# A change to a kernel

A Trainium2 kernel in raw Bass for eight cores. Each change is traced through the code before it is run; then its result is given, and at the end why.

## The inputs

From the reference program:

~~~python
kernel_name = 'mk_conv_seq_d4_conv_nchw384_r4_48164e'
~~~

The reference program's inputs, by name, type and shape, before any split over the cores:

~~~text
x: float32 [16, 96, 16, 16]
L0_conv_norm1_w: float32 [96]
L0_conv_norm2_w: float32 [96]
L0_conv_w_qkv: float32 [96, 288]
L0_conv_b_qkv: float32 [288]
L0_conv_w_proj: float32 [96, 96]
L0_conv_b_proj: float32 [96]
L0_conv_w_mlp1: float32 [96, 384]
L0_conv_b_mlp1: float32 [384]
L0_conv_w_mlp2: float32 [384, 96]
L0_conv_b_mlp2: float32 [96]
L1_conv_weight: float32 [96, 1, 3, 3]
L1_conv_bias: float32 [96]
L2_conv_W1: float32 [8, 96]
L2_conv_W2_1: float32 [8, 12]
L2_conv_W2_2: float32 [8]
L2_conv_W3: float32 [8, 96]
L2_conv_Wfc: float32 [96, 24]
L3_conv_g1: float32 [96]
L3_conv_b1: float32 [96]
L3_conv_Wc: float32 [96, 16, 3, 3]
L3_conv_g2: float32 [96]
L3_conv_b2: float32 [96]
L3_conv_w_fc1: float32 [96, 384]
L3_conv_b_fc1: float32 [384]
L3_conv_w_fc2: float32 [384, 96]
L3_conv_b_fc2: float32 [96]
~~~

## The kernel

This version passes the check below. Parts that the changes do not touch are left out, as marked.

~~~python
from contextlib import ExitStack
import numpy as np
import concourse.bass as bass
from concourse import mybir
F32 = mybir.dt.float32
F32R = mybir.dt.float32r
I32 = mybir.dt.int32
ALU = mybir.AluOpType
ACT = mybir.ActivationFunctionType
AX = mybir.AxisListType
CORES = 8
BATCH, DIM, SIDE = 16, 96, 16
IMGS = BATCH // CORES
PIX = SIDE * SIDE
HEADS, WIN, SHIFT = 8, 8, 4
HD = DIM // HEADS
WTOK = WIN * WIN
WSIDE = SIDE // WIN
NWIN = WSIDE * WSIDE
HPAIRS = HEADS // 2
DVE_KEYS, ACT_KEYS = (4, 1), (1, 3)
HROWS = 32
OUTR = HPAIRS * HROWS
HID = 4 * DIM
MT = HID // 128
GROUPS = 6
GC = DIM // GROUPS
ITERS = 25
EPS = 1e-6
LN_EPS = 1e-5
TINY = 2.0 ** -60
INV_EPS = float(np.float32(1.0) / np.float32(EPS))
RANK = 8
GROWS = 32
PAIRS = GROUPS // 2
PCH = 2 * GC
SLOTS = 4
HALF = SLOTS * GC
BLK = SIDE // 2
OUTER = BLK + 1
PADW = SIDE + 2
BCOL = BLK * BLK
OCOL = OUTER * OUTER
PIXELS = [(r, c) for r in range(2) for c in range(2)]
NEAR = [(dy, dx) for dy in range(2) for dx in range(2)]
FACTOR_GROUPS = ((0, 1), (2, 3), (4, 5))
RATIO_GROUPS = ((0, 2), (1, 3), (4, 5))
FACTOR_PLACE = {g: (c, h) for c, pair in enumerate(FACTOR_GROUPS) for h, g in enumerate(pair)}
RATIO_PLACE = {g: (c, h) for c, pair in enumerate(RATIO_GROUPS) for h, g in enumerate(pair)}
FOUR, TWO = slice(0, 2), slice(2, 3)
PARTS = (FOUR, TWO)
PART_GROUPS = ((0, 1, 2, 3), (4, 5))
SCALE = float(HD) ** -0.5
UNROLL = ((0, SHIFT, SIDE - SHIFT), (SIDE - SHIFT, 0, SHIFT))
FIX = 2.0 ** -16
BOUND = 2.0 ** 15
WMIN = 2.0 ** -14
SQRT2 = float(np.float32(np.sqrt(2.0)))
LN_EXP_SET, SIGMOID_SET, GELU_SET = 6, 2, 10
V_N1, V_N2, V_BQ, V_BK, V_BV, V_BPROJ, V_BM2, V_L1B, V_G2, V_B2, V_BF2, V_W21 = range(12)
V_L1W = 12
V_W1 = V_L1W + 9
V_W3 = V_W1 + GROWS
V_BM1 = V_W3 + GROWS
V_BF1 = V_BM1 + MT
V_G1 = V_BF1 + MT
V_B1 = V_G1 + 1
V_HM = V_B1 + 1
V_PM = V_HM + GROWS
V_GS = V_PM + PAIRS
V_N = V_GS + 1
C_ID = 0
C_SLOT = C_ID + 128
C_RECROW = C_SLOT + 2 * PCH
C_RECCOL = C_RECROW + 128
C_COLMASK = C_RECCOL + 128
C_PLACE = C_COLMASK + PAIRS * GC
C_PLACEONE = C_PLACE + GC + GROUPS * PCH
C_BACK = C_PLACEONE + 3 * GC
C_HEADS = C_BACK + SLOTS * PCH
C_CENTRE = C_HEADS + HROWS
C_N = C_CENTRE + DIM
def shape_constants():
# ... lines 84 to 94 left out
    q = np.arange(2 * PCH)
    c[:, C_SLOT:C_SLOT + 2 * PCH] = slot[:, None] == q[None, :] // GC
    factor_chunk, factor_half = np.array([FACTOR_PLACE[g] for g in k // GC]).T
    ratio_chunk, ratio_half = np.array([RATIO_PLACE[g] for g in k // GC]).T
    c[0:DIM, C_RECROW:C_RECROW + 128] = (factor_half[:, None] == half) & (k[:, None] % GC == chan)
    c[0:DIM, C_RECCOL:C_RECCOL + 128] = ratio_half[:, None] == half
    q = np.arange(PAIRS * GC)
    c[0:DIM, C_COLMASK:C_COLMASK + PAIRS * GC] = (ratio_chunk[:, None] == q // GC) & (k[:, None] % GC == q % GC)
    for g in range(GROUPS):
        c[g * GC:g * GC + GC, C_PLACE + GC + g * PCH:C_PLACE + GC + g * PCH + GC] = np.eye(GC)
    c[0:DIM, C_PLACEONE + GC:C_PLACEONE + 2 * GC] = 1.0
    for s in range(SLOTS):
        c[:, C_BACK + s * PCH:C_BACK + s * PCH + PCH] = (slot[:, None] == s) & (half[:, None] * GC + chan[:, None] == np.arange(PCH))
    row = np.arange(HROWS)
    c[:, C_HEADS:C_HEADS + HROWS] = (p[:, None] // WTOK == row[None, :] // HD) | (row[None, :] >= 2 * HD)
    return v, c
def program(nc, t):
    ctx = ExitStack()
    with ctx:
        def sb(name, shape, dt=F32):
            return ctx.enter_context(nc.sbuf_tensor(name, shape, dt))
        image = [ctx.enter_context(nc.psum_tensor(f"image{j}", [128, PAIRS, 512], F32)) for j in range(IMGS)]
        bank = [image[i // PAIRS][:, i % PAIRS] for i in range(IMGS * PAIRS)]
        bank += [ctx.enter_context(nc.psum_tensor(f"sums{j}", [128, 512], F32))[:, :] for j in range(IMGS)]
# ... lines 119 to 122 left out
        w96 = sb("w96", [DIM, 2 * HID])
        w128 = sb("w128", [128, 2 * MT + 1, DIM])
        wfc = sb("wfc", [3 * GROWS, DIM])
        wm1, wf1 = w96[:, 0:HID], w96[:, HID:2 * HID]
        wm2, wf2, wproj = w128[:, 0:MT], w128[:, MT:2 * MT], w128[:, 2 * MT]
        ident = con[:, C_ID:C_ID + 128]
        slot_ones = con[:, C_SLOT:C_SLOT + 2 * PCH]
        head_ones = con[:, C_HEADS:C_HEADS + HROWS]
# ... lines 131 to 134 left out
        def place(g, c):
            at = C_PLACE + GC + g * PCH - c * GC
            return con[0:DIM, at:at + PCH]
        def place_sum(c):
            at = C_PLACEONE + GC - c * GC
            return con[0:DIM, at:at + PCH]
        def back(s):
            return con[:, C_BACK + s * PCH:C_BACK + s * PCH + PCH]
        def v(col, n=1, rows=DIM):
            return vec[0:rows, col:col + n]
        xw = sb("xw", [DIM, IMGS, PIX])
        x = sb("x", [DIM, IMGS, PIX])
# ... lines 147 to 158 left out
        ao = sb("ao", [OUTR, IMGS, PIX])
        hid = sb("hid", [128, IMGS, MT, PIX])
        x1 = sb("x1", [DIM, IMGS, PIX])
        qi = sb("qi", [DIM, IMGS, PIX], I32)
        qg = sb("qg", [DIM, IMGS, SIDE, SIDE])
# ... lines 164 to 198 left out
        yn = sb("yn", [DIM, IMGS, PIX])
        bf1 = sb("bf1", [128, MT])
        hid2 = sb("hid2", [128, IMGS, MT, PIX])
        out_t = sb("out_t", [DIM, IMGS, PIX])
        names = """ld_xw ld_x ld_vec ld_wqkv ld_wrow ld_con ld_w96 ld_w128 ld_wfc out_done mean_made vb_zero xq_zero tap w_tot
            ld_band
            a_sq a_var a_ln a_rs a_xn w_fold w_inv w_sums w_rec w_abs w_norm m1_fold
            b_qk b_kn b_qn b_v b_q b_kh b_kb b_ka b_kp b_va b_s b_mx b_sub b_exp b_pt b_pta b_ptd b_sums b_ln b_rs b_o b_ao b_pb b_pbs b_pr b_h
            c_sq c_var c_ln c_rs c_xn d_f1 d_g d_f2 d_x1 d_clip d_int d_gt d_qn d_hi d_lo diag_made
            f_c f_y f_pool g_mm g_cmb g_log g_lgs f_s
            h_c h_zc h_sq h_sq_act h_var h_ln h_rs h_g h_xm h_sum h_put h_s1 h_s1r h_nx h_init rec0 r0
            j_back j_z2 j_c j_sq j_var j_ln j_rs j_yn j_zb k_bias k_bf k_fold k_f1 k_g k_f2 k_out""".split()
        names += [f"{n}{j}" for j in range(IMGS) for n in """rec_four rec_two ln_four ln_two y_four y_two tu_four tu_two
            nu_four nu_two cv_four cv_two hp_four hp_two hsum lns hrec hn_four hn_two""".split()]
        S = {n: ctx.enter_context(nc.semaphore(n)) for n in names}
        block = ctx.enter_context(nc.Block())
        def tokens(w):
            return slice(w * WTOK, w * WTOK + WTOK)
        def full(a):
            return a[tuple(slice(None) for _ in a.shape)]
        def made_values(j, e):
            return bank[VAL[j]][64 * e:64 * e + 64, 0:NWIN * DIM // 2].rearrange("p (w g s) -> p w g s", w=NWIN, g=HPAIRS)
        def own_values(j, e):
            return vb[64 * e:64 * e + 64, j].rearrange("p w (g s) -> p w g s", g=HPAIRS)[:, :, :, e * HD:e * HD + HD]
        def pixels(tile, j):
            return tile[:, j].rearrange("p r c -> p (r c)")
        def half_parts(h):
            return slice(h * HALF, h * HALF + HALF)
        def parity(tile, j, row, col):
            return tile[:, j].rearrange("p (i r k c) -> p i r k c", r=2, k=BLK, c=2)[:, :, row, :, col]
        def outer(cols, dy, dx):
            return cols.rearrange("p (i k) -> p i k", i=OUTER)[:, dy:dy + BLK, dx:dx + BLK]
        def square(cols):
            return cols.rearrange("p (i k) -> p i k", i=BLK)
        def recon_of(j, chunks):
            return image[j][:, chunks, 0:OCOL]
        def corr_of(j, chunks):
            return image[j][:, chunks, 0:BCOL]
        QK, VAL, SCORE, PROB, OUT, SUMS, PROJ, WTOT = (0, 1), (2, 3), (4, 5, 6, 7), (0, 1, 2, 3), (4, 6), (5, 7), (0, 1), 6
        VAR_A, VAR_C = (6, 7), (0, 2)
        F1, F2 = ((1, 3, 4), (6, 7, 0)), (5, 6)
        TAPS, GATE, BIAS = (5, 4), 7, 5
        LN1, PUT, PUT_SUM = (3, 4), (5, 6), (7, 3)
        SUM = (6, 7)
        BACK, LN2 = (0, 3), (1, 4)
        K1, K2 = ((2, 0, 6), (5, 3, 7)), (1, 4)
        sums = [bank[SUM[j]][:, 0:BCOL] for j in range(IMGS)]
        def sums_over(j, chunks):
            return sums[j].unsqueeze(1).to_broadcast([128, chunks.stop - chunks.start, BCOL])
        def load_functions(act, which):
            act.add_instruction(mybir.InstLoadActFuncSet(act_func_set_id=which, name=nc.get_next_instruction_name(),
                                                         engine=mybir.EngineType.Activation))
        @block.sync
        def _(sp):
            def load(dst, src):
                sp.dma_start(full(dst), full(t[src])).then_inc(S["ld_" + src], 16)
            load(xw, "xw")
            load(vec, "vec")
            sp.wait_ge(S["ld_xw"], 16)
            sp.wait_ge(S["ld_wqkv"], 16)
            sp.wait_ge(S["ld_vec"], 16)
            load(wrow, "wrow")
            load(con, "con")
            load(band, "band")
            load(w128, "w128")
            load(x, "x")
            load(w96, "w96")
            load(wfc, "wfc")
            for j in range(IMGS):
                sp.wait_ge(S["k_out"], j + 1)
                sp.dma_start(t["out"][:, j], out_t[:, j]).then_inc(S["out_done"], 16)
            sp.wait_ge(S["out_done"], 32)
        @block.gpsimd
        def _(pool):
            nc.gpsimd.memset(vb[:, :, :, :], 0.0).then_inc(S["vb_zero"], 1)
            for tile in (xq_high, xq_low):
# ... lines 275 to 277 left out
            for j in range(IMGS):
                pool.wait_ge(S["b_kn"], j + 1)
                for h in range(DVE_KEYS[j] + ACT_KEYS[j], HEADS):
                    nc.gpsimd.tensor_scalar(kb[:, j, h, :], ks[:, j, :], v(V_BK), v(V_HM + h), ALU.add, ALU.mult).then_inc(S["b_kp"], 1)
            pool.wait_ge(S["ld_con"], 16)
            pool.wait_ge(S["w_inv"], 1)
            nc.gpsimd.tensor_scalar(wcol[:, :], col_mask, wsum[:, 1:2], 0.0, ALU.mult, ALU.add).then_inc(S["w_sums"], 1)
            nc.gpsimd.tensor_scalar(wpair[:, :], v(V_PM, PAIRS), wsum[:, 1:2], 0.0, ALU.mult, ALU.add).then_inc(S["w_sums"], 1)
            pool.wait_ge(S["w_rec"], 1)
            for c in range(PAIRS):
                pool.wait_ge(S["w_abs"], 2 * c + 2)
                w_in = band[:, 1, c].rearrange("p n o -> p (n o)")
                at = PAIRS * GC + c
                nc.gpsimd.tensor_scalar(w_in, w_in, wrec[:, at:at + 1], 0.0, ALU.mult, ALU.add).then_inc(S["w_norm"], 1)
                w_out = band[:, 0, c].rearrange("p n (s o) -> p (n s) o", o=GC)
                nc.gpsimd.tensor_tensor(w_out, w_out, wrec[:, c * GC:c * GC + GC].unsqueeze(1)
                                        .to_broadcast([128, len(NEAR) * SLOTS, GC]), ALU.mult).then_inc(S["w_norm"], 1)
        @block.scalar
        def _(act):
            act.dma_start(full(wqkv), full(t["wqkv"])).then_inc(S["ld_wqkv"], 16)
            load_functions(act, LN_EXP_SET)
            def log_exp(y_out, src, bias, scale, logs, done, n):
                nc.scalar.activation(y_out, src, ACT.Ln, bias=bias).then_inc(S[logs], 1)
                act.wait_ge(S[logs], n)
                nc.scalar.activation(y_out, y_out, ACT.Exp, scale=scale).then_inc(S[done], 1)
# ... lines 303 to 306 left out
            def queries(j):
                act.wait_ge(S["b_qn"], j + 1)
                nc.scalar.activation(qs[:, j, :], qs[:, j, :], ACT.Identity, bias=v(V_BQ)).then_inc(S["b_q"], 1)
            def keys(j):
                act.wait_ge(S["b_kn"], j + 1)
                for h in range(DVE_KEYS[j], DVE_KEYS[j] + ACT_KEYS[j]):
                    nc.scalar.activation(kb[:, j, h, :], ks[:, j, :], ACT.Identity, scale=v(V_HM + h), bias=bk_heads[:, h:h + 1]
                                         ).then_inc(S["b_ka"], 1)
# ... lines 315 to 318 left out
            def exps(k):
                act.wait_ge(S["b_sub"], k + 1)
                nc.scalar.activation(sx[:, k], sx[:, k], ACT.Exp, scale=SCALE).then_inc(S["b_exp"], 1)
            def transposed(k):
                act.wait_ge(S["b_pt"], k + 1)
                nc.scalar.copy(pt[:, k].rearrange("p h n -> p (h n)"), bank[PROB[k]][:, :]).then_inc(S["b_pta"], 1)
            def values(j):
                act.wait_ge(S["b_v"], j + 1)
                for e in range(2):
                    nc.scalar.copy(own_values(j, e), made_values(j, e)).then_inc(S["b_va"], 1)
            def reciprocal_sums(j):
                act.wait_ge(S["b_sums"], j + 1)
                log_exp(rsum[:, j, :], bank[SUMS[j]][0:OUTR, 0:PIX], 0.0, -1.0, "b_ln", "b_rs", j + 1)
# ... lines 332 to 343 left out
            for j in range(IMGS):
                act.wait_ge(S["b_h"], j + 1)
                nc.scalar.square(sq[:, j, :], x[:, j, :]).then_inc(S["c_sq"], 1)
            for j in range(IMGS):
# ... lines 348 to 350 left out
            for j in range(IMGS):
                for m in range(MT):
                    act.wait_ge(S["d_f1"], j * MT + m + 1)
                    nc.scalar.activation(hid[:, j, m, :], bank[F1[j][m]][:, 0:PIX], ACT.Gelu, bias=v(V_BM1 + m, 1, 128)
                                         ).then_inc(S["d_g"], 1)
            load_functions(act, SIGMOID_SET)
            def high(j):
                act.wait_ge(S["d_qn"], (j + 1) * 4)
                act.wait_ge(S["xq_zero"], 2)
                nc.scalar.mul(xq_high[:, j, 1:1 + SIDE, 1:1 + SIDE], qn[:, j], FIX).then_inc(S["d_hi"], 1)
            high(0)
            high(1)
            def convolved(j):
                act.wait_ge(S["f_c"], j + 1)
                nc.scalar.activation(y[:, j], bank[TAPS[j]][0:DIM, 0:PIX], ACT.Identity,
                                     bias=l1b[:, 3:4], accum_out=pooled[:, 0, j:j + 1]).then_inc(S["f_y"], 1)
            def gated(j):
                act.wait_ge(S["g_lgs"], j + 1)
                nc.scalar.activation(zs[:, j], y[:, j], ACT.Sigmoid, bias=lgs[:, j:j + 1]
                                     ).then_inc(S["f_s"], 1)
# ... lines 371 to 380 left out
            def seed(i, j, part):
                chunks, tag = PARTS[part], ("four", "two")[part] + str(j)
                act.wait_ge(S["rec_" + tag], i)
                nc.scalar.activation(ry[:, j, chunks], recon_of(j, chunks), ACT.Ln, bias=TINY).then_inc(S["ln_" + tag], 1)
                act.wait_ge(S["ln_" + tag], i)
                nc.scalar.activation(ry[:, j, chunks], ry[:, j, chunks], ACT.Exp, scale=-1.0).then_inc(S["y_" + tag], 1)
            def inverse_sums(i, j):
                act.wait_ge(S[f"hsum{j}"], i + 1)
                nc.scalar.activation(sums[j], sums[j], ACT.Ln, bias=TINY).then_inc(S[f"lns{j}"], 1)
                act.wait_ge(S[f"lns{j}"], i + 1)
                nc.scalar.activation(sums[j], sums[j], ACT.Exp, scale=-1.0).then_inc(S[f"hrec{j}"], 1)
# ... lines 392 to 400 left out
            def centred_square(h):
                act.wait_ge(S["j_c"], h + 1)
                nc.scalar.square(sq2[:, h, :], bank[LN2[h]][0:DIM, 0:PIX]).then_inc(S["j_sq"], 1)
            def log_variance(h):
                act.wait_ge(S["j_var"], h + 1)
                nc.scalar.activation(sq2[:, h, :], bank[LN2[h]][0:DIM, PIX:2 * PIX], ACT.Ln, bias=LN_EPS).then_inc(S["j_ln"], 1)
            def inverse_deviation(h):
                act.wait_ge(S["j_ln"], h + 1)
                nc.scalar.activation(sq2[:, h, :], sq2[:, h, :], ACT.Exp, scale=-0.5).then_inc(S["j_rs"], 1)
# ... lines 410 to 416 left out
            for h in range(2):
                for m in range(MT):
                    act.wait_ge(S["k_f1"], h * MT + m + 1)
                    nc.scalar.activation(hid2[:, h, m, :], bank[K1[h][m]][:, 0:PIX], ACT.Gelu, bias=bf1[:, m:m + 1]
                                         ).then_inc(S["k_g"], 1)
        @block.vector
        def _(dve):
            link_sem = ctx.enter_context(nc.semaphore("dve_link"))
            count = [0]
            def link(ins):
                count[0] += 1
                ins.then_inc(link_sem, 1)
                dve.wait_ge(link_sem, count[0])
# ... lines 430 to 434 left out
            dve.wait_ge(S["ld_wqkv"], 16)
            nc.vector.tensor_scalar(wqkv[:, :], wqkv[:, :], v(V_N1), None, ALU.mult).then_inc(S["w_fold"], 1)
            dve.wait_ge(S["ld_wrow"], 16)
            link(nc.vector.scalar_tensor_tensor(out=wabs[:, :], in0=wrow[:, :], scalar=-1.0, in1=wrow[:, :], op0=ALU.mult, op1=ALU.max))
            link(nc.vector.tensor_reduce(wsum[:, 0:1], wabs[:, :], AX.X, ALU.add))
            link(nc.vector.tensor_scalar(wsum[:, 0:1], wsum[:, 0:1], EPS, None, ALU.max))
            nc.vector.reciprocal(wsum[:, 1:2], wsum[:, 0:1]).then_inc(S["w_inv"], 1)
            nc.vector.tensor_scalar(bk_heads[:, :], v(V_HM, HEADS), v(V_BK), None, ALU.mult).then_inc(S["b_kh"], 1)
            def scaled(j):
                dve.wait_ge(S["a_rs"], j + 1)
                dve.wait_ge(S["b_qk"], j + 1)
                for tile, at, done in ((ks, PIX, "b_kn"), (qs, 0, "b_qn")):
                    nc.vector.tensor_tensor(tile[:, j, :], bank[QK[j]][0:DIM, at:at + PIX], sq[:, j, :], ALU.mult).then_inc(S[done], 1)
            def keys(j):
                dve.wait_ge(S["b_kn"], j + 1)
                for h in range(DVE_KEYS[j]):
                    ins = nc.vector.tensor_scalar(kb[:, j, h, :], ks[:, j, :], v(V_BK), v(V_HM + h), ALU.add, ALU.mult)
                ins.then_inc(S["b_kb"], 1)
            def for_values(j):
                nc.vector.tensor_tensor(xn[:, j, :], xw[:, j, :], sq[:, j, :], ALU.mult).then_inc(S["a_xn"], 1)
# ... lines 455 to 460 left out
            def maxima(k):
                s3 = bank[SCORE[k]][:, :].rearrange("p (h n) -> p h n", h=HEADS)
                dve.wait_ge(S["b_s"], k + 1)
                nc.vector.tensor_reduce(mx[:, k, :], s3, AX.X, ALU.max).then_inc(S["b_mx"], 1)
                dve.wait_ge(S["b_mx"], k + 1)
                nc.vector.tensor_tensor(sx[:, k], s3, mx[:, k, :].unsqueeze(2).to_broadcast([128, HEADS, WTOK]),
                                        ALU.subtract).then_inc(S["b_sub"], 1)
# ... lines 468 to 471 left out
            def transposed(k):
                dve.wait_ge(S["b_pt"], k + 1)
                nc.vector.tensor_copy(pt[:, k].rearrange("p h n -> p (h n)"), bank[PROB[k]][:, :]).then_inc(S["b_ptd"], 1)
# ... lines 475 to 477 left out
            def absolute_weights(c, m):
                w = band[:, m, c].rearrange("p n o -> p (n o)").bitcast(I32)
                nc.vector.tensor_scalar(w, w, 0x7FFFFFFF, None, ALU.bitwise_and).then_inc(S["w_abs"], 1)
            def after(n):
                dve.wait_ge(S["tap"], n)
            def over_sums(j):
                dve.wait_ge(S["b_o"], j + 1)
                dve.wait_ge(S["b_rs"], j + 1)
                nc.vector.tensor_tensor(ao[:, j, :], bank[OUT[j]][0:OUTR, 0:PIX], rsum[:, j, :], ALU.mult).then_inc(S["b_ao"], 1)
            def attention_residual(j):
                dve.wait_ge(S["b_pr"], j + 1)
                nc.vector.scalar_tensor_tensor(out=x[:, j, :], in0=bank[PROJ[j]][0:DIM, 0:PIX], scalar=pbias[:, :],
                                               in1=x[:, j, :], op0=ALU.add, op1=ALU.add).then_inc(S["b_h"], 1)
            w9, absw, man, pw, up, sg = vec[0:DIM, V_L1W:V_L1W + 9], *(l1w[:, k, :] for k in range(5))
            nc.vector.scalar_tensor_tensor(out=absw, in0=w9, scalar=-1.0, in1=w9, op0=ALU.mult, op1=ALU.max).then_inc(S["tap"], 1)
            nc.vector.tensor_scalar(man, w9, 0.0, None, ALU.is_gt).then_inc(S["tap"], 1)
            nc.vector.tensor_scalar(sg, w9, 0.0, None, ALU.is_lt).then_inc(S["tap"], 1)
            dve.wait_ge(S["ld_band"], 16)
            absolute_weights(0, 1)
            after(3)
            nc.vector.tensor_scalar(absw, absw, WMIN, 1.0, ALU.max, ALU.min).then_inc(S["tap"], 1)
            nc.vector.tensor_tensor(sg, man, sg, ALU.subtract).then_inc(S["tap"], 1)
            absolute_weights(0, 0)
            after(5)
            nc.vector.tensor_scalar(l1i[:, 0, :], absw.bitcast(I32), 0x7FFFFF, 0x3F800000, ALU.bitwise_and, ALU.bitwise_or).then_inc(S["tap"], 1)
            nc.vector.tensor_scalar(l1i[:, 1, :], absw.bitcast(I32), 0x7F800000, None, ALU.bitwise_and).then_inc(S["tap"], 1)
            absolute_weights(1, 1)
            after(7)
            nc.vector.tensor_scalar(up, l1i[:, 0, :].bitcast(F32), SQRT2, 1.0, ALU.is_gt, ALU.add).then_inc(S["tap"], 1)
            dve.wait_ge(S["b_pb"], 1)
            nc.vector.tensor_tensor(pbias[:, :], bank[PROJ[0]][0:DIM, PIX:PIX + 1], v(V_BPROJ), ALU.add).then_inc(S["b_pbs"], 1)
            over_sums(0)
            after(8)
            nc.vector.tensor_tensor(pw, l1i[:, 1, :].bitcast(F32), up, ALU.mult).then_inc(S["tap"], 1)
            absolute_weights(1, 0)
            dve.wait_ge(S["ld_w96"], 16)
            nc.vector.tensor_scalar(wm1, wm1, v(V_N2), None, ALU.mult).then_inc(S["m1_fold"], 1)
            over_sums(1)
            dve.wait_ge(S["ld_x"], 16)
            dve.wait_ge(S["b_pbs"], 1)
            attention_residual(0)
            after(9)
            nc.vector.tensor_tensor(pw, pw, sg, ALU.mult).then_inc(S["tap"], 1)
            dve.wait_ge(S["k_bias"], 1)
            nc.vector.tensor_tensor(bf1[:, :], bank[BIAS][:, 0:MT], v(V_BF1, MT, 128), ALU.add).then_inc(S["k_bf"], 1)
            attention_residual(1)
            absolute_weights(2, 1)
            absolute_weights(2, 0)
            b0, b1, b2, b3 = (l1b[:, k:k + 1] for k in range(4))
            nc.vector.tensor_scalar(b0, v(V_L1B), -BOUND, BOUND - 1, ALU.max, ALU.min).then_inc(S["tap"], 1)
            dve.wait_ge(S["ld_con"], 16)
            for j in range(IMGS):
                dve.wait_ge(S["c_rs"], j + 1)
                nc.vector.tensor_tensor(xn[:, j, :], x[:, j, :], sq[:, j, :], ALU.mult).then_inc(S["c_xn"], 1)
            def diagonal(k):
                return nc.vector.tensor_scalar(diag[:, k, :], con[0:DIM, C_ID:C_ID + DIM], pw[:, k:k + 1], None, ALU.mult)
            after(11)
            nc.vector.tensor_scalar(l1bi[:, :], b0, 1.0 / FIX, None, ALU.mult).then_inc(S["tap"], 1)
            diagonal(0)
            after(12)
            nc.vector.tensor_scalar(b1, l1bi[:, :], FIX, None, ALU.mult).then_inc(S["tap"], 1)
            diagonal(1)
            after(13)
            nc.vector.tensor_tensor(b2, b1, b0, ALU.is_gt).then_inc(S["tap"], 1)
            diagonal(2)
            after(14)
            nc.vector.scalar_tensor_tensor(out=b3, in0=b2, scalar=-FIX, in1=b1, op0=ALU.mult, op1=ALU.add).then_inc(S["tap"], 1)
            for k in range(3, 9):
                ins = diagonal(k)
            ins.then_inc(S["diag_made"], 1)
            nc.vector.tensor_scalar(w2blk[:, :], v(V_HM, GROWS), v(V_W21), None, ALU.mult).then_inc(S["tap"], 1)
            def residual(j):
                dve.wait_ge(S["d_f2"], j + 1)
                nc.vector.scalar_tensor_tensor(out=x1[:, j, :], in0=bank[F2[j]][0:DIM, 0:PIX], scalar=v(V_BM2), in1=x[:, j, :],
                                               op0=ALU.add, op1=ALU.add).then_inc(S["d_x1"], 1)
            def clip(j):
                dve.wait_ge(S["d_x1"], j + 1)
                nc.vector.tensor_scalar(x1[:, j, :], x1[:, j, :], -BOUND, BOUND - 1, ALU.max, ALU.min).then_inc(S["d_clip"], 1)
            def to_int(j):
                dve.wait_ge(S["d_clip"], j + 1)
                nc.vector.tensor_scalar(qi[:, j, :], x1[:, j, :], 1.0 / FIX, None, ALU.mult).then_inc(S["d_int"], 1)
            def rounded_up(j):
                dve.wait_ge(S["d_int"], j + 1)
                nc.vector.scalar_tensor_tensor(out=pixels(qg, j), in0=qi[:, j, :], scalar=FIX, in1=x1[:, j, :], op0=ALU.mult, op1=ALU.is_gt
                                               ).then_inc(S["d_gt"], 1)
            def round_down(j, part):
                (r_from, r_to, rn), (c_from, c_to, cn) = UNROLL[part // 2], UNROLL[part % 2]
                rolled = slice(r_from, r_from + rn), slice(c_from, c_from + cn)
                dve.wait_ge(S["d_gt"], j + 1)
                nc.vector.tensor_tensor(qn[:, j, r_to:r_to + rn, c_to:c_to + cn],
                                        qi[:, j].rearrange("p (r c) -> p r c", r=SIDE)[:, *rolled], qg[:, j, *rolled], ALU.subtract
                                        ).then_inc(S["d_qn"], 1)
            def low(j):
                dve.wait_ge(S["d_hi"], j + 1)
                at = slice(1, 1 + SIDE)
                nc.vector.scalar_tensor_tensor(out=xq_low[:, j, at, at], in0=qn[:, j], scalar=FIX, in1=xq_high[:, j, at, at].bitcast(F32),
                                               op0=ALU.mult, op1=ALU.subtract).then_inc(S["d_lo"], 1)
            for step in (residual, clip, to_int, rounded_up):
                step(0)
            for part in range(4):
                round_down(0, part)
            for step in (residual, clip, to_int):
                step(1)
            low(0)
            rounded_up(1)
            for part in range(4):
                round_down(1, part)
            low(1)
            def first_reciprocal(c):
                dve.wait_ge(S["rec0"], 1)
                nc.vector.reciprocal(r0[:, c], image[0][:, c, 0:OCOL]).then_inc(S["r0"], 1)
            def extremes(j):
                dve.wait_ge(S["f_y"], j + 1)
                for n, op in enumerate((ALU.max, ALU.min)):
                    nc.vector.tensor_reduce(pooled[:, n + 1, j:j + 1], y[:, j], AX.X, op).then_inc(S["f_pool"], 1)
            def combined(j):
                dve.wait_ge(S["g_mm"], j + 1)
                nc.vector.tensor_scalar(cmb[:, j:j + 1], bank[GATE][0:3 * GROWS, j:j + 1], v(V_GS), None, ALU.mult).then_inc(S["g_cmb"], 1)
            def logits(j):
                dve.wait_ge(S["g_log"], j + 1)
                nc.vector.tensor_copy(lgs[:, j:j + 1], bank[GATE][0:DIM, 8 + j:9 + j]).then_inc(S["g_lgs"], 1)
            extremes(0)
            first_reciprocal(0)
            combined(0)
            first_reciprocal(1)
            logits(0)
            nc.vector.tensor_scalar(wf1, wf1, v(V_G2), None, ALU.mult).then_inc(S["k_fold"], 1)
            extremes(1)
            combined(1)
            logits(1)
            first_reciprocal(2)
            dve.wait_ge(S["h_c"], 2)
            nc.vector.tensor_copy(zc[:, :], bank[LN1[1]][0:DIM, 0:PIX]).then_inc(S["h_zc"], 1)
            dve.wait_ge(S["h_zc"], 1)
            nc.vector.tensor_tensor(zq[:, 1], zc[:, :], zc[:, :], ALU.mult).then_inc(S["h_sq"], 1)
            def normalised_input(j):
                dve.wait_ge(S["h_rs"], j + 1)
                nc.vector.scalar_tensor_tensor(out=zx[:, j], in0=zc[:, :] if j else bank[LN1[0]][0:DIM, 0:PIX], scalar=v(V_G1), in1=zr[:, j],
                                               op0=ALU.mult, op1=ALU.mult).then_inc(S["h_g"], 1)
                dve.wait_ge(S["h_g"], j + 1)
                nc.vector.tensor_scalar(zx[:, j], zx[:, j], v(V_B1), EPS, ALU.add, ALU.max).then_inc(S["h_xm"], 1)
            def placed_input(j):
                dve.wait_ge(S["h_sum"], j + 1)
                nc.vector.tensor_scalar(s1[:, j], bank[PUT_SUM[j]][:, 0:OCOL], EPS, None, ALU.max).then_inc(S["h_s1"], 1)
                dve.wait_ge(S["h_s1"], j + 1)
                nc.vector.reciprocal(s1r[:, j], s1[:, j]).then_inc(S["h_s1r"], 1)
                dve.wait_ge(S["h_s1r"], j + 1)
                dve.wait_ge(S["h_put"], j + 1)
                nc.vector.tensor_tensor(nx[:, j], bank[PUT[j]][:, 0:PAIRS * OCOL].rearrange("p (c n) -> p c n", c=PAIRS),
                                        s1r[:, j].unsqueeze(1).to_broadcast([128, PAIRS, OCOL]), ALU.mult).then_inc(S["h_nx"], 1)
            def tagged(j, part):
                return PARTS[part], ("four", "two")[part] + str(j)
            def first_ratio(j, part):
                chunks, tag = tagged(j, part)
                dve.wait_ge(S["h_nx"], j + 1)
                nc.vector.scalar_tensor_tensor(out=nf[:, j, chunks], in0=r0[:, chunks], scalar=INV_EPS, in1=nx[:, j, chunks],
                                               op0=ALU.min, op1=ALU.mult).then_inc(S["nu_" + tag], 1)
            def newton_product(i, j, part):
                chunks, tag = tagged(j, part)
                dve.wait_ge(S["y_" + tag], i)
                nc.vector.scalar_tensor_tensor(out=rt[:, j, chunks], in0=recon_of(j, chunks), scalar=TINY, in1=ry[:, j, chunks],
                                               op0=ALU.add, op1=ALU.mult).then_inc(S["tu_" + tag], 1)
            def seed_ratio(i, j, part):
                chunks, tag = tagged(j, part)
                dve.wait_ge(S["y_" + tag], i)
                nc.vector.scalar_tensor_tensor(out=ru[:, j, chunks], in0=ry[:, j, chunks], scalar=INV_EPS, in1=nx[:, j, chunks],
                                               op0=ALU.min, op1=ALU.mult).then_inc(S["tu_" + tag], 1)
            def ratio(i, j, part):
                chunks, tag = tagged(j, part)
                dve.wait_ge(S["tu_" + tag], 2 * i)
                nc.vector.scalar_tensor_tensor(out=nf[:, j, chunks], in0=rt[:, j, chunks], scalar=2.0, in1=ru[:, j, chunks],
                                               op0=ALU.subtract, op1=ALU.mult).then_inc(S["nu_" + tag], 1)
            def update(i, j, part):
                chunks, tag = tagged(j, part)
                dve.wait_ge(S["cv_" + tag], i + 1)
                nc.vector.scalar_tensor_tensor(out=hf[:, j, chunks], in0=corr_of(j, chunks), scalar=-1.0 if i else 1.0, in1=hf[:, j, chunks],
                                               op0=ALU.mult, op1=ALU.mult).then_inc(S["hp_" + tag], 1)
            def normalise(i, j, part):
                chunks, tag = tagged(j, part)
                dve.wait_ge(S[f"hrec{j}"], i + 1)
                nc.vector.scalar_tensor_tensor(out=hf[:, j, chunks], in0=sums_over(j, chunks), scalar=INV_EPS, in1=hf[:, j, chunks],
                                               op0=ALU.min, op1=ALU.mult).then_inc(S["hn_" + tag], 1)
            for j in range(IMGS):
                normalised_input(j)
# ... lines 662 to 696 left out
            for j in range(IMGS):
                dve.wait_ge(S["j_back"], j + 1)
                nc.vector.tensor_tensor(z2[:, j], bank[BACK[j]][0:DIM, 0:PIX], zs[:, j], ALU.add).then_inc(S["j_z2"], 1)
            for h in range(IMGS):
                dve.wait_ge(S["j_rs"], h + 1)
                nc.vector.tensor_tensor(yn[:, h, :], bank[LN2[h]][0:DIM, 0:PIX], sq2[:, h, :], ALU.mult).then_inc(S["j_yn"], 1)
            for h in range(2):
                dve.wait_ge(S["j_c"], h + 1)
                nc.vector.tensor_scalar(z2[:, h, :], z2[:, h, :], v(V_BF2), None, ALU.add).then_inc(S["j_zb"], 1)
            for h in range(2):
                dve.wait_ge(S["k_f2"], h + 1)
                dve.wait_ge(S["j_zb"], h + 1)
                nc.vector.tensor_tensor(out_t[:, h, :], bank[K2[h]][0:DIM, 0:PIX], z2[:, h, :], ALU.add).then_inc(S["k_out"], 1)
        @block.tensor
        def _(pe):
            def keep_busy(products, b, at=0):
                zeros = nc.const_aps.tensor(0.0, [128, 128], F32)
                for _ in range(products):
                    nc.tensor.matmul(bank[b][0:32, at:at + 128], zeros[:, 0:32], zeros, start=True, stop=True)
            keep_busy(9, 4)
            pe.wait_ge(S["mean_made"], 1)
            def mean_square(j):
                pe.wait_ge(S["a_sq"], j + 1)
                nc.tensor.matmul(bank[VAR_A[j]][0:DIM, 0:PIX], mean_mat, sq[:, j, :], start=True, stop=True).then_inc(S["a_var"], 1)
            def project(j):
                if j == 0:
                    pe.wait_ge(S["w_fold"], 1)
                xf = xw[:, j, :]
                nc.tensor.matmul(bank[QK[j]][0:DIM, PIX:2 * PIX], wqkv[:, DIM:2 * DIM], xf, start=True, stop=True)
                nc.tensor.matmul(bank[QK[j]][0:DIM, 0:PIX], wqkv[:, 0:DIM], xf, start=True, stop=True).then_inc(S["b_qk"], 1)
            def project_values(j):
                pe.wait_ge(S["a_xn"], j + 1)
                wv = wqkv[:, 2 * DIM:3 * DIM].rearrange("p (g e s) -> p g e s", g=HPAIRS, e=2)
                for w in range(NWIN):
                    for e in range(2):
                        at = w * DIM // 2
                        mm = nc.tensor.matmul(bank[VAL[j]][64 * e:64 * e + 64, at:at + DIM // 2], xn[:, j, tokens(w)], wv[:, :, e, :],
                                              start=True, stop=True)
                mm.then_inc(S["b_v"], 1)
            def scores(k):
                j, p = divmod(k, 2)
                pe.wait_ge(S["b_q"], j + 1)
                pe.wait_ge(S["b_kb"], j + 1)
                pe.wait_ge(S["b_ka"], sum(ACT_KEYS[0:j + 1]))
                pe.wait_ge(S["b_kp"], sum(HEADS - a - b for a, b in zip(DVE_KEYS[0:j + 1], ACT_KEYS)))
                for n in range(2):
                    w = 2 * p + n
                    mm = nc.tensor.matmul(bank[SCORE[k]][64 * n:64 * n + 64, :], qs[:, j, tokens(w)], kb[:, j, :, tokens(w)],
                                          start=True, stop=True)
                mm.then_inc(S["b_s"], 1)
            def transpose(k):
                pe.wait_ge(S["b_exp"], k + 1)
                probs = sx[:, k].rearrange("p h n -> p (h n)")
                for hp in range(HPAIRS):
                    mm = nc.tensor.transpose(bank[PROB[k]][:, hp * 128:hp * 128 + 128], probs[:, hp * 128:hp * 128 + 128], ident)
                mm.then_inc(S["b_pt"], 1)
            def attend_sums(k):
# ... lines 754 to 765 left out
            def attend_values(k):
                j, p = divmod(k, 2)
                out = bank[OUT[j]][:, 0:PIX].rearrange("p (u r z c) -> p u z r c", u=WSIDE, r=WIN, z=WSIDE)
                for n in range(2):
                    for hp in range(HPAIRS):
                        rows = slice(hp * HROWS, hp * HROWS + HROWS)
                        mm = nc.tensor.matmul(out[rows, p, n], vb[:, j, 2 * p + n, rows],
                                              pt[:, k, hp, n * WTOK:n * WTOK + WTOK].rearrange("p (r c) -> p r c", r=WIN),
                                              start=True, stop=True)
                if p:
                    mm.then_inc(S["b_o"], 1)
            def project_out(j):
                pe.wait_ge(S["b_ao"], j + 1)
                nc.tensor.matmul(bank[PROJ[j]][0:DIM, 0:PIX], wproj, ao[:, j, :], start=True, stop=True).then_inc(S["b_pr"], 1)
# ... lines 780 to 791 left out
            transpose(1)
            pe.wait_ge(S["b_va"], 2 * IMGS)
            attend_sums(0)
            attend_values(0)
            transpose(2)
            pe.wait_ge(S["w_sums"], 2)
            at = PIX + PAIRS * GC
            nc.tensor.matmul(bank[WTOT][:, PIX:at], rec_col, wcol[:, :], start=True, stop=True)
            nc.tensor.matmul(bank[WTOT][:, at:at + PAIRS], rec_row, wpair[:, :], start=True, stop=True).then_inc(S["w_tot"], 1)
            transpose(3)
            attend_sums(1)
            attend_values(1)
            pe.wait_ge(S["ld_w128"], 16)
            nc.tensor.matmul(bank[PROJ[0]][0:DIM, PIX:PIX + 1], wproj, v(V_BV, 1, OUTR), start=True, stop=True).then_inc(S["b_pb"], 1)
            pe.wait_ge(S["w_rec"], 1)
            attend_sums(2)
            attend_sums(3)
            attend_values(2)
            attend_values(3)
            project_out(0)
            pe.wait_ge(S["ld_w96"], 16)
            for m in range(MT):
                mm = nc.tensor.matmul(bank[BIAS][:, m:m + 1], wf1[:, m * 128:m * 128 + 128], v(V_B2), start=True, stop=True)
            mm.then_inc(S["k_bias"], 1)
            project_out(1)
            for j in range(IMGS):
                pe.wait_ge(S["c_sq"], j + 1)
                nc.tensor.matmul(bank[VAR_C[j]][0:DIM, 0:PIX], mean_mat, sq[:, j, :], start=True, stop=True).then_inc(S["c_var"], 1)
                keep_busy(1, 3)
            pe.wait_ge(S["m1_fold"], 1)
            def expand(j, m):
                nc.tensor.matmul(bank[F1[j][m]][:, 0:PIX], wm1[:, m * 128:m * 128 + 128], xn[:, j, :],
                                 start=True, stop=True).then_inc(S["d_f1"], 1)
            def contract(j, m):
                pe.wait_ge(S["d_g"], j * MT + m + 1)
                return nc.tensor.matmul(bank[F2[j]][0:DIM, 0:PIX], wm2[:, m, :], hid[:, j, m, :], start=(m == 0), stop=(m == MT - 1))
            pe.wait_ge(S["c_xn"], 1)
            for m in range(MT):
                expand(0, m)
            pe.wait_ge(S["c_xn"], 2)
            for m in range(MT - 1):
                expand(1, m)
            pe.wait_ge(S["k_bf"], 1)
            for m in range(MT):
                mm = contract(0, m)
            mm.then_inc(S["d_f2"], 1)
            expand(1, MT - 1)
            for m in range(MT):
                mm = contract(1, m)
            mm.then_inc(S["d_f2"], 1)
            def reconstruction(j, part, taken=None):
                for n, (dy, dx) in enumerate(NEAR):
                    for k, g in enumerate(PART_GROUPS[part]):
                        (c, h), (q, to) = FACTOR_PLACE[g], RATIO_PLACE[g]
                        rows, out = half_parts(h), image[j][half_parts(to), q, 0:OCOL]
                        mm = nc.tensor.matmul(outer(out, dy, dx), band[rows, 1, c, n], square(hf[rows, j, c]), start=(n == 0),
                                              stop=(n == len(NEAR) - 1), skip_group_check=True)
                        if taken and n == 0 and k == 1:
                            mm.then_inc(S[taken], -1)
                return mm
            def reconstruct(j, part):
                tag = ("four", "two")[part] + str(j)
                pe.wait_ge(S["hn_" + tag], 1)
                reconstruction(j, part, "hn_" + tag).then_inc(S["rec_" + tag], 1)
            def correlate(j, part, summed=None):
                tag = ("four", "two")[part] + str(j)
                pe.wait_ge(S["nu_" + tag], 1)
                for n, (dy, dx) in enumerate(NEAR):
                    for k, g in enumerate(PART_GROUPS[part]):
                        (c, to), (q, h) = FACTOR_PLACE[g], RATIO_PLACE[g]
                        rows, out = half_parts(h), image[j][half_parts(to), c, 0:BCOL]
                        mm = nc.tensor.matmul(square(out), band[rows, 0, q, n], outer(nf[rows, j, q], dy, dx), start=(n == 0),
                                              stop=(n == len(NEAR) - 1), skip_group_check=True)
                        if n == 0 and k == 1:
                            mm.then_inc(S["nu_" + tag], -1)
                        if summed and n == 1 and k == 0:
                            mm.then_inc(S[summed], -1)
                mm.then_inc(S["cv_" + tag], 1)
            def factor_sums(j, part, first, last):
                tag = ("four", "two")[part] + str(j)
                pe.wait_ge(S["hp_" + tag], 1)
                chunks = range(PARTS[part].start, PARTS[part].stop)
                for c in chunks:
                    for half in range(2):
                        mm = nc.tensor.matmul(sums[j][half_parts(half)], slot_ones, hf[:, j, c], start=(first and c == chunks[0]),
                                              stop=(last and c == chunks[-1]))
                        if half == 1 and c == chunks[0] and not (last and c == chunks[-1]):
                            mm.then_inc(S["hp_" + tag], -1)
                if last:
                    mm.then_inc(S[f"hsum{j}"], 1)
# ... lines 882 to 885 left out
            def taps(j, n, ks):
                for k in ks:
                    mm = nc.tensor.matmul(bank[TAPS[j]][0:DIM, 0:PIX], diag[:, k, :],
                                          (xq_high, xq_low)[n][:, j, k // 3:k // 3 + SIDE, k % 3:k % 3 + SIDE],
                                          start=(n == 0 and k == 0), stop=(n == 1 and k == 8))
                return mm
            zeros = nc.const_aps.tensor(0.0, [128, 128], F32)
            def cleared(b, n):
                nc.tensor.matmul(bank[b][:, 0:n], zeros, con[:, 0:n], start=True, stop=True)
            def gate(j):
                pe.wait_ge(S["f_y"], j + 1)
                pe.wait_ge(S["f_pool"], 2 * (j + 1))
                for n, w in enumerate((v(V_W1, GROWS), w2blk[:, :], v(V_W3, GROWS))):
                    rows = slice(n * GROWS, n * GROWS + GROWS)
                    mm = nc.tensor.matmul(bank[GATE][rows, j:j + 1], w, pooled[:, n, j:j + 1], start=True, stop=True)
                mm.then_inc(S["g_mm"], 1)
            def gate_logits(j):
                pe.wait_ge(S["g_cmb"], j + 1)
                nc.tensor.matmul(bank[GATE][0:DIM, 8 + j:9 + j], wfc[:, :], cmb[:, j:j + 1], start=True, stop=True).then_inc(S["g_log"], 1)
            def centred(j):
                pe.wait_ge(S["f_s"], j + 1)
                nc.tensor.matmul(bank[LN1[j]][0:DIM, 0:PIX], centre_mat, zs[:, j], start=True, stop=True).then_inc(S["h_c"], 1)
            def variance(j):
                pe.wait_ge(S[("h_sq_act", "h_sq")[j]], 1)
                nc.tensor.matmul(bank[LN1[j]][0:DIM, PIX:2 * PIX], mean_mat, zq[:, j], start=True, stop=True).then_inc(S["h_var"], 1)
            pe.wait_ge(S["diag_made"], 1)
            pe.wait_ge(S["d_hi"], 1)
            taps(0, 0, range(9))
            pe.wait_ge(S["d_lo"], 1)
            taps(0, 1, range(9)).then_inc(S["f_c"], 1)
            pe.wait_ge(S["d_hi"], 2)
            taps(1, 0, range(9))
            pe.wait_ge(S["d_lo"], 2)
            taps(1, 1, range(3))
            gate(0)
            taps(1, 1, range(3, 9)).then_inc(S["f_c"], 1)
            pe.wait_ge(S["ld_wfc"], 16)
            gate_logits(0)
            pe.wait_ge(S["d_x1"], IMGS)
            for j in range(IMGS):
                cleared(PUT[j], PAIRS * OCOL)
            keep_busy(2, PUT[1], PIX)
            centred(0)
            pe.wait_ge(S["g_lgs"], 1)
            gate(1)
            gate_logits(1)
            variance(0)
            keep_busy(1, PUT[1], PIX)
            centred(1)
            pe.wait_ge(S["g_lgs"], IMGS)
            cleared(PUT_SUM[0], OCOL)
            keep_busy(3, PUT[1], PIX)
            variance(1)
            keep_busy(1, PUT[1], PIX)
            pe.wait_ge(S["h_g"], 1)
            cleared(PUT_SUM[1], OCOL)
            def put_sum(j):
                out = bank[PUT_SUM[j]]
                pe.wait_ge(S["h_xm"], j + 1)
                for c in range(2):
                    for quarter in range(4):
                        row, col = 1 - quarter % 2, 1 - c
                        rows = slice(quarter * PCH, quarter * PCH + PCH)
                        mm = nc.tensor.matmul(outer(out[rows, 0:OCOL], row, col), place_sum(c), parity(zx, j, row, col), start=False,
                                              stop=(c == 1), skip_group_check=True)
                mm.then_inc(S["h_sum"], 1)
            def put_input(j):
                out = bank[PUT[j]]
                for q, pair in enumerate(RATIO_GROUPS):
                    for c in range(2):
                        for quarter in range(4):
                            row, col = 1 - quarter % 2, 1 - c
                            rows = slice(quarter * PCH, quarter * PCH + PCH)
                            mm = nc.tensor.matmul(outer(out[rows, q * OCOL:q * OCOL + OCOL], row, col), place(pair[quarter // 2], c),
                                                  parity(zx, j, row, col), start=False, stop=(c == 1), skip_group_check=True)
                mm.then_inc(S["h_put"], 1)
            for j in range(IMGS):
                put_sum(j)
                put_input(j)
            def correlations_and_sums():
                correlate(0, 0)
                correlate(0, 1)
                factor_sums(0, 0, True, False)
                factor_sums(0, 1, False, True)
                correlate(1, 1, summed="hp_two0")
                correlate(1, 0)
            def sums_of_image_1():
                factor_sums(1, 1, True, False)
                factor_sums(1, 0, False, True)
            def next_reconstruction():
                reconstruct(0, 0)
                sums_of_image_1()
                reconstruct(0, 1)
# ... lines 979 to 1005 left out
            for h in range(IMGS):
                pe.wait_ge(S["j_yn"], h + 1)
                for m in range(MT):
                    nc.tensor.matmul(bank[K1[h][m]][:, 0:PIX], wf1[:, m * 128:m * 128 + 128], yn[:, h, :], start=True, stop=True
                                     ).then_inc(S["k_f1"], 1)
            for h in range(2):
                for m in range(MT):
                    pe.wait_ge(S["k_g"], h * MT + m + 1)
                    mm = nc.tensor.matmul(bank[K2[h]][0:DIM, 0:PIX], wf2[:, m, :], hid2[:, h, m, :], start=(m == 0), stop=(m == MT - 1))
                mm.then_inc(S["k_f2"], 1)
def core_arrays(a):
    vec, con = shape_constants()
    def col(c, arr):
        arr = np.asarray(arr)
        arr = arr.reshape(arr.shape[0], -1)
        vec[0:arr.shape[0], c:c + arr.shape[1]] = arr
    def head_rows(arr):
        rows = np.zeros((HPAIRS, HROWS, arr.shape[1]), np.float32)
        rows[:, 0:2 * HD] = arr.reshape(HPAIRS, 2 * HD, arr.shape[1])
        return rows.reshape(OUTR, arr.shape[1])
    bqkv = a["L0_conv_b_qkv"]
    for c, arr in ((V_N1, a["L0_conv_norm1_w"]), (V_N2, a["L0_conv_norm2_w"]), (V_BQ, bqkv[0:DIM]), (V_BK, bqkv[DIM:2 * DIM]),
                   (V_BV, head_rows(bqkv[2 * DIM:, None])), (V_BPROJ, a["L0_conv_b_proj"]), (V_BM2, a["L0_conv_b_mlp2"]),
                   (V_L1B, a["L1_conv_bias"]), (V_G1, a["L3_conv_g1"]), (V_B1, a["L3_conv_b1"]),
                   (V_G2, a["L3_conv_g2"]), (V_B2, a["L3_conv_b2"]), (V_BF2, a["L3_conv_b_fc2"]),
                   (V_W21, a["L2_conv_W2_1"].reshape(DIM)), (V_L1W, a["L1_conv_weight"].reshape(DIM, 9)),
                   (V_W1, a["L2_conv_W1"].T), (V_W3, a["L2_conv_W3"].T),
                   (V_BM1, a["L0_conv_b_mlp1"].reshape(MT, 128).T), (V_BF1, a["L3_conv_b_fc1"].reshape(MT, 128).T)):
        col(c, arr)
    wfc = np.zeros((3, GROWS, DIM), np.float32)
# ... lines 1036 to 1050 left out
    w96 = np.concatenate([a["L0_conv_w_mlp1"], a["L3_conv_w_fc1"]], axis=1)
    w128 = np.concatenate([a[k].reshape(MT, 128, DIM).transpose(1, 0, 2) for k in ("L0_conv_w_mlp2", "L3_conv_w_fc2")]
                          + [head_rows(a["L0_conv_w_proj"])[:, None]], axis=1)
    return {"vec": vec, "con": con, "wqkv": a["L0_conv_w_qkv"], "wrow": a["L3_conv_Wc"].reshape(DIM, GC * 9),
            "band": band.reshape(128, 2, PAIRS, len(NEAR), HALF), "w96": w96, "w128": w128, "wfc": wfc.reshape(3 * GROWS, DIM)}
def kernel(**inputs):
# ... lines 1057 to 1061 left out
    for axis in (2, 3):
        lead = (slice(None),) * axis
        xr = np.concatenate([xr[lead + (slice(SHIFT, None),)], xr[lead + (slice(0, SHIFT),)]], axis=axis)
    maps = []
    for core in range(CORES):
        mine = xr[core * IMGS:(core + 1) * IMGS].transpose(1, 0, 2, 3)
        windows = mine.reshape(DIM, IMGS, WSIDE, WIN, WSIDE, WIN).transpose(0, 1, 2, 4, 3, 5)
        maps.append({**shared, "in_x": np.ascontiguousarray(mine).reshape(DIM, IMGS, PIX),
                     "in_xw": np.ascontiguousarray(windows).reshape(DIM, IMGS, PIX)})
    nc = _bacc.Bacc("TRN2", target_bir_lowering=False, num_devices=CORES)
    t = {k[3:]: nc.dram_tensor(k, val.shape, mybir.dt.from_np(val.dtype), kind="ExternalInput").ap()
         for k, val in maps[0].items()}
    t["out"] = nc.dram_tensor("out_0", (DIM, IMGS, PIX), F32, kind="ExternalOutput").ap()
    program(nc, t)
    r = _run(nc, maps, core_ids=list(range(CORES)))
    each = [r.results[core]["out_0"].reshape(DIM, IMGS, SIDE, SIDE).transpose(1, 0, 2, 3) for core in range(CORES)]
    return np.ascontiguousarray(np.concatenate(each, axis=0))
~~~

## The check

Each version is built for the chip and then run in the instruction-level simulator with its race detector on. The run must end, and the outputs must be finite and agree with the reference within bounds. A version can fail by a data race, a semaphore race, a deadlock, NaN or inf, wrong values, a read of memory that it has not written, or a refusal by the build. The simulator fills memory that was never written with NaN and refuses most reads of bytes that still belong to an earlier tile.

## Change 1, to the kernel above

~~~diff
--- before.py
+++ after.py
@@ -236,7 +236,7 @@
             return image[j][:, chunks, 0:BCOL]
         QK, VAL, SCORE, PROB, OUT, SUMS, PROJ, WTOT = (0, 1), (2, 3), (4, 5, 6, 7), (0, 1, 2, 3), (4, 6), (5, 7), (0, 1), 6
         VAR_A, VAR_C = (6, 7), (0, 2)
-        F1, F2 = ((1, 3, 4), (6, 7, 0)), (5, 6)
+        F1, F2 = ((3, 4, 6), (2, 0, 1)), (5, 7)
         TAPS, GATE, BIAS = (5, 4), 7, 5
         LN1, PUT, PUT_SUM = (3, 4), (5, 6), (7, 3)
         SUM = (6, 7)
@@ -523,6 +523,9 @@
             attention_residual(1)
             absolute_weights(2, 1)
             absolute_weights(2, 0)
+            for j in range(IMGS):
+                dve.wait_ge(S["b_h"], j + 1)
+                nc.vector.tensor_scalar(x1[:, j, :], x[:, j, :], v(V_BM2), None, ALU.add).then_inc(S["d_x1"], 1)
             b0, b1, b2, b3 = (l1b[:, k:k + 1] for k in range(4))
             nc.vector.tensor_scalar(b0, v(V_L1B), -BOUND, BOUND - 1, ALU.max, ALU.min).then_inc(S["tap"], 1)
             dve.wait_ge(S["ld_con"], 16)
@@ -546,13 +549,9 @@
                 ins = diagonal(k)
             ins.then_inc(S["diag_made"], 1)
             nc.vector.tensor_scalar(w2blk[:, :], v(V_HM, GROWS), v(V_W21), None, ALU.mult).then_inc(S["tap"], 1)
-            def residual(j):
+            def clip(j):
                 dve.wait_ge(S["d_f2"], j + 1)
-                nc.vector.scalar_tensor_tensor(out=x1[:, j, :], in0=bank[F2[j]][0:DIM, 0:PIX], scalar=v(V_BM2), in1=x[:, j, :],
-                                               op0=ALU.add, op1=ALU.add).then_inc(S["d_x1"], 1)
-            def clip(j):
-                dve.wait_ge(S["d_x1"], j + 1)
-                nc.vector.tensor_scalar(x1[:, j, :], x1[:, j, :], -BOUND, BOUND - 1, ALU.max, ALU.min).then_inc(S["d_clip"], 1)
+                nc.vector.tensor_scalar(x1[:, j, :], bank[F2[j]][0:DIM, 0:PIX], -BOUND, BOUND - 1, ALU.max, ALU.min).then_inc(S["d_clip"], 1)
             def to_int(j):
                 dve.wait_ge(S["d_clip"], j + 1)
                 nc.vector.tensor_scalar(qi[:, j, :], x1[:, j, :], 1.0 / FIX, None, ALU.mult).then_inc(S["d_int"], 1)
@@ -572,11 +571,11 @@
                 at = slice(1, 1 + SIDE)
                 nc.vector.scalar_tensor_tensor(out=xq_low[:, j, at, at], in0=qn[:, j], scalar=FIX, in1=xq_high[:, j, at, at].bitcast(F32),
                                                op0=ALU.mult, op1=ALU.subtract).then_inc(S["d_lo"], 1)
-            for step in (residual, clip, to_int, rounded_up):
+            for step in (clip, to_int, rounded_up):
                 step(0)
             for part in range(4):
                 round_down(0, part)
-            for step in (residual, clip, to_int):
+            for step in (clip, to_int):
                 step(1)
             low(0)
             rounded_up(1)
@@ -824,14 +823,17 @@
                                  start=True, stop=True).then_inc(S["d_f1"], 1)
             def contract(j, m):
                 pe.wait_ge(S["d_g"], j * MT + m + 1)
-                return nc.tensor.matmul(bank[F2[j]][0:DIM, 0:PIX], wm2[:, m, :], hid[:, j, m, :], start=(m == 0), stop=(m == MT - 1))
+                return nc.tensor.matmul(bank[F2[j]][0:DIM, 0:PIX], wm2[:, m, :], hid[:, j, m, :], start=False, stop=(m == MT - 1))
+            pe.wait_ge(S["k_bf"], 1)
+            for j in range(IMGS):
+                pe.wait_ge(S["d_x1"], j + 1)
+                nc.tensor.matmul(bank[F2[j]][0:DIM, 0:PIX], ident[0:DIM, 0:DIM], x1[:, j, :], start=True, stop=False)
             pe.wait_ge(S["c_xn"], 1)
             for m in range(MT):
                 expand(0, m)
             pe.wait_ge(S["c_xn"], 2)
             for m in range(MT - 1):
                 expand(1, m)
-            pe.wait_ge(S["k_bf"], 1)
             for m in range(MT):
                 mm = contract(0, m)
             mm.then_inc(S["d_f2"], 1)
@@ -921,7 +923,6 @@
             taps(1, 1, range(3, 9)).then_inc(S["f_c"], 1)
             pe.wait_ge(S["ld_wfc"], 16)
             gate_logits(0)
-            pe.wait_ge(S["d_x1"], IMGS)
             for j in range(IMGS):
                 cleared(PUT[j], PAIRS * OCOL)
             keep_busy(2, PUT[1], PIX)
~~~

### Trace

1. The hunks, in order.
 - Hunk 1: `F1` becomes ((3, 4, 6), (2, 0, 1)) and `F2` becomes (5, 7).
 - Hunk 2: the DVE gains two `tensor_scalar` ops writing `x1[:, j] = x + b_mlp2`, with `d_x1` incremented once each.
 - Hunk 3: `residual` goes; `clip` waits `d_f2` and reads `bank[F2[j]]` directly.
 - Hunk 4: the step lists lose `residual`.
 - Hunk 5: PE seeds `F2[j]` with an identity matmul of `x1` under `start=True`; `contract` uses `start=False`; the `k_bf` wait moves ahead of the seeds.
 - Hunk 6: `pe.wait_ge(S["d_x1"], IMGS)` before the PUT clears is removed.

2. Hunk 1, expansions of image 0 into banks 3, 4, 6, issued after `c_xn` ≥ 1.
 - Bank 3 last held PROB[3] and `keep_busy(1, 3)`. It was in `F1[0]` before, but the closing order is that `attend_values(3)` consumes `pt`, so the probability copies have been made. Those waits sit in the left-out `attend_sums`. What is printed is that `b_ao` follows `b_o`, which follows `attend_values` using `pt`.
 - Bank 4 is OUT[0], read by `over_sums(0)`; `project_out(0)` waits `b_ao` ≥ 1.
 - Bank 6 is OUT[1] and WTOT. OUT[1] is read by `over_sums(1)`, and `project_out(1)` waits `b_ao` ≥ 2. The WTOT consumer is covered by PE's `w_rec` wait, although the reading line itself is left out.

3. Expansions of image 1 into banks 2, 0, 1.
 - Could expand(1,0) hit bank 2 while ACT reads VAR_C[1] there? It follows `c_xn` ≥ 2. DVE gives that only after `c_rs` ≥ 2, which is the end of the Ln/Exp pair whose Ln reads the bank (ACT lines partly left out; the names and the A-side pattern agree).
 - Bank 0 is VAR_C[0] and PROJ[0]. `attention_residual(0)` and the `pbias` read precede `c_xn` on DVE, and `b_h` gates `c_sq`.
 - Bank 1 is PROJ[1], read by `attention_residual(1)`. `b_h` = 2 precedes `c_sq` 2, hence `c_xn` 2. expand(1,2) comes later still.
 - Each of the six expansions has its own bank, so no gelu reads a bank that PE is rewriting.

4. F2 = (5, 7): does the seed overwrite live data?
 - Bank 5 holds SUMS[0] and BIAS columns 0:3. The BIAS read is `bf1`, which increments `k_bf`, and `pe.wait_ge(S["k_bf"], 1)` now stands ahead of the seeds. SUMS[0] is read by the ACT Ln; `b_rs` then leads to `b_ao`, then `project_out(0)`.
 - Bank 7 holds SUMS[1], whose Ln precedes `b_rs` = 2, then `over_sums(1)`, then `b_ao` = 2, which `project_out(1)` waited for. Both banks are free.

5. Hunk 2 on DVE. `dve.wait_ge(S["b_h"], j + 1)` orders the read of `x` behind the residual that wrote it, which matters because the Trainium skill's VectorE page says the drain does not make a same-engine read-after-write safe. The operands are SBUF [96, 256] with a pointer scalar [96, 1], which is legal. The vector `vec` is used earlier on the same queue. `x` is not written afterwards in printed lines. The neighbours `absolute_weights(2, 0)` and the `b0` op touch other tiles, and no `tap` count changes, so `after(11)` keeps its meaning.

6. Is there a wait cycle? PE at the seeds needs `k_bf` = 1 and `d_x1` = 1, 2. DVE reaches these after `b_pr` 1 and 2 (project_out, earlier on PE) and `k_bias` (earlier on PE). They stand ahead of DVE's `c_rs` wait. `c_rs` needs `c_var`, issued by PE before the seeds. DVE's later `d_f2` waits follow all `c_xn` increments. Every edge points backwards, and no cycle forms.

7. Seed operands. `ident[0:DIM, 0:DIM]` is a [96, 96] identity from `con`. Its load is ordered ahead of PE: pool waits `ld_con` 16 before `w_sums`, and PE waited `w_sums` ≥ 2. `load(con, "con")` is issued on SP from a float32 DRAM tensor; the skill's DMA page allows casts only from GpSimd, so `con` is float32, as is `x1` by `sb`'s default. Products are x1·1 plus finite zeros, so the seed is x + b_mlp2.

8. Accumulation bits. Could the products overwrite the seed, or land on stale data? The seed writes partitions 0–95, columns 0:256, with `start=True`; the PSUM page says this clears the bank over the written quadrants and sets those columns. The contracts write the same 96 × 256 region with `start=False` and so add. Between seed(0) and contract(0,0) PE writes banks 7, 3, 4, 6, 2, 0; between seed(1) and contract(1,0), also 5 and 1, and never 7. No clear intervenes. Trips: contract(0,0), (0,1), (0,2) wait `d_g` 1, 2, 3; image 1 waits 4, 5, 6; stop falls on m = 2. The result is x + b_mlp2 + mlp, the old residual with a different rounding order.

9. Hunk 3. `clip(j)` overwrites `x1[:, j]`, which the seed matmul read. It waits `d_f2` ≥ j + 1, attached to the third contract. The TensorE page states matmuls complete in program order, so the seed's read is over. That wait also orders the PSUM read behind its writers. During clip(0) on bank 5, PE writes banks 1 and 7; no shared bank. One PSUM input with immediates is legal. `to_int` waits `d_clip`, and `rounded_up` follows `d_int`. Hunk 4 leaves those waits met.

10. Later users of 5 and 7. taps(0) writes bank 5 after `d_hi` 1, which follows `d_qn` 4, `d_gt`, `d_int`, `d_clip` 1: clip(0) has read. gate(0) writes bank 7 after PE's `d_lo` ≥ 2, and clip(1) precedes low(0) and low(1) on DVE, with `d_hi` 2 tied to `d_clip` 2. taps(1) reuses bank 4, whose gelu was covered by contract(0,1)'s `d_g` wait.

11. Hunk 6. The removed wait guarded PUT = (5, 6) against the old F2 readers. Now bank 5's last reader before `cleared(5)` is convolved(0) on ACT, and gate(0) waits `f_y` ≥ 1. Bank 6's last reader is the gelu of (0,2); contract(0,2) waited `d_g` ≥ 3. Bank 7's clear still follows `g_lgs`. LN1[0] = 3 follows `d_g` 1.

12. The first reconstruction in banks 0–2 is in left-out lines after the contractions; by then contract(1,2) has waited `d_g` 6, so the gelus of banks 2, 0, 1 are done.

13. Semaphore `d_x1` now reaches 1 and 2 in order from one engine, and its only printed waits are the seed's. Any wait on it in unprinted lines is not judged.

14. Weighing: no fault was found. The riskiest access is the clip writing over `x1` and reading the seeded bank, closed by `dve.wait_ge(S["d_f2"], j + 1)`; next is the lost PUT guard, closed by `f_y` and `d_g`. The version is expected to pass.

Verdict before the run: it passes the check (chance of passing: 90 in 100).

### Result

The version passed the check. It also gave the right result on a Trainium2 chip.

## Why change 1 passed

A near version failed with a data race:

~~~text
RaceCondition: Single-core race (core 0)
READ(x) without proper synchronization with prior op WRITE(x) which is DVE instruction #49, but this READ is only synchronized with DVE instructions through #48.
Prior Instruction I-898 : DVE TensorScalarPtr wait:S[b_pr]>=1 out=[dt.float32@x_set:[[512, 96], [1, 256]]] in=[dt.float32@image0_set:[[1536, 96], [1, 256]], dt.float32@pbias_set:[[1, 96], [1, 1]], dt.float32@x_set:[[512, 96], [1, 256]]] op0=AluOpType.add reverse0=False op1=AluOpType.add reverse1=False apply_transpose=False is_tensor_scalar_addr=False is_scalar_tensor_tensor=True is_tensor_tensor_scan=False negate_second_output=False  update:S[b_h]++1
[cut]
~~~

From that version to this one:

~~~diff
--- before.py
+++ after.py
@@ -525,4 +525,5 @@
             absolute_weights(2, 0)
             for j in range(IMGS):
+                dve.wait_ge(S["b_h"], j + 1)
                 nc.vector.tensor_scalar(x1[:, j, :], x[:, j, :], v(V_BM2), None, ALU.add).then_inc(S["d_x1"], 1)
             b0, b1, b2, b3 = (l1b[:, k:k + 1] for k in range(4))
~~~

The easiest place to break was the new early read of `x`. The seed needs `x1 = x + b_mlp2`, and the change puts that `tensor_scalar` on VectorE shortly after `attention_residual(1)`, which writes `x`. Both run on one engine, but issue order alone does not make the written bytes visible to the next read; the VectorE skill page says its drain is no such fence.

In the near version the line `dve.wait_ge(S["b_h"], j + 1)` is absent. Its message names the pair: a READ of `x` against DVE instruction #49, I-898, the `TensorScalarPtr` on `image0_set` that writes `x` with `S[b_h]++1`. The shown wait `S[b_pr]>=1` identifies it as `attention_residual(0)`. The reader's own line is cut, but the one line that differs between the two versions stands right before the added `tensor_scalar`, which points to that op for j = 0. The restored line waits for exactly the counter that the writer raises, so the read follows completion.

The seeds and the clip hold by printed lines: `k_bf` before the seeds frees bank 5, `project_out(1)`'s `b_ao` wait frees bank 7, `start=False` adds to the seed in its own bank, and `d_f2` orders `clip` behind both the seed's read of `x1` and the sums.

The trace in hindsight. The forecast was right. Step 5 decided it: it named the `b_h` wait and the page rule that the near version's race then showed. Step 14 ranked "the clip writing over `x1`" as riskiest, while the pair that actually failed nearby was the read of `x`; the clip's closing line is nonetheless sound. Steps 2, 3, 12 and 13 rested partly on left-out lines (the probability copies, the WTOT reader, the `c_ln` operations, the first reconstruction, other waits on `d_x1`); the pass settles those for the simulator, and the chip run gave the right result. Step 11's removal of the `d_x1` guard is likewise confirmed harmless.

To carry over. When a change adds a VectorE read of a tile that an earlier VectorE instruction wrote, look before the read for a wait that proves the writer complete (on its own completion count, as here, or on something that follows from it) or an explicit drain; queue order and the per-op DRAIN of the VectorE page do not supply it.
